# A change to a kernel

A Trainium2 kernel in Tile for eight cores. Each change is traced through the code before it is run; then its result is given, and at the end why.

## The kernel

This version passes the check below. Lines that stand in the diff are not repeated here, as marked.

~~~python
import numpy as np, ml_dtypes
from concourse import mybir, bass
from concourse.libnrt import PhysicalAddress, logical_to_physical_core_id, get_dma_mask_from_physical
BF = mybir.dt.bfloat16
F32 = mybir.dt.float32
ALU = mybir.AluOpType
ACT = mybir.ActivationFunctionType
AX = mybir.AxisListType
NEG = -1.0e30
def input_shard_spec():
    b = ("core_a", "core_b")
    c = ("core_a", "core_b", "hbm")
    return {
        "x": (b, None, None),
        "ctx_512": (b, None, None),
        "L0_ffn_expert_gate_w": (c, None, None),
        "L0_ffn_expert_up_w": (c, None, None),
        "L0_ffn_expert_down_w": (c, None, None),
        "L0_ffn_shared_gate_w": (c, None),
        "L0_ffn_shared_up_w": (c, None),
        "L0_ffn_shared_down_w": (None, c),
    }
def dest(arm, r):
    lg = arm.logical - arm.logical % 8 + r
    ph = logical_to_physical_core_id(lg, arm.node_id_4, trn_type="TRN2")
    pa = PhysicalAddress.from_phys(ph, node_id=arm.node_id_4)
    return pa, get_dma_mask_from_physical(arm.pa.phys, ph)
def tables():
    bf = ml_dtypes.bfloat16
    ident = np.eye(128, dtype=np.float32)
    ev = np.arange(0, 128, 2)
    order = np.concatenate([ev, ev + 1, ev])
    perm = np.zeros((128, 192), np.float32)
    perm[order, np.arange(192)] = 1
    d = (np.arange(128) % 64) % 8
    freq = 10000.0 ** (-d / 8.0)
    th = freq[:, None] * np.arange(256)[None]
    cos, sin = np.cos(th), np.sin(th) * np.where(np.arange(128) < 64, -1, 1)[:, None]
    hm = (((np.arange(128) % 64) // 8)[:, None] == np.arange(8)[None]).astype(np.float32)
    ctab = np.concatenate([ident, perm, cos, sin, hm], 1).astype(np.float32).astype(bf)
    pt = []
    for p in range(2):
        rows = np.concatenate([64 * p + np.arange(64), 128 + 64 * p + np.arange(64)])
        mq = np.where(np.arange(256)[None] > rows[:, None], NEG, 0.0)
        mt0 = mq[0:64, 0:128].T
        mt1 = mq[64:128, 128:256].T
        pt.append(np.concatenate([mq, mt0, mt1, cos[:, rows], sin[:, rows]], 1))
    ptab = np.stack(pt).astype(np.float32).astype(bf)
    return ctab, ptab
def kernel(tc, ins, outs):
    nc = tc.nc
    V, S, P, T, SP = nc.vector, nc.scalar, nc.gpsimd, nc.tensor, nc.sync
    out = outs[0]
    g = lambda n: ins[n]
    ct_np, pt_np = tables()
# ... lines 56 to 64 stand in the diff
        every2 = sb.tile([128, 8, 1024], BF, name="every2")
        h0T = sb.tile([128, 256], BF, name="h0T")
        pair = sb.tile([128, 2, 256], BF, name="pair")
        res = sb.tile([128, 256], BF, name="res")
        every = sb.tile([128, 8, 256], BF, name="every")
        psp = SP.partition_id()
        pv = V.partition_id()
        pvec = V.snap(pv % 2)
        xb = sb.tile([128, 2, 256], BF, name="xb")
        SP.dma_start(out=xb[:], in_=g("x")[0].rearrange("(t p) d -> p t d", p=128))
        ctab = sb.tile([128, 840], BF, name="ctab")
        S.dma_start(out=ctab[:], in_=ctab_d[:, :])
# ... lines 77 to 101 stand in the diff
            SP.dma_start(out=wg[:, i, 0:3, :], in_=ev[0:330, :].rearrange("(c p) h -> p c h", p=110))
            SP.dma_start(out=wg[0:22, i, 3, :], in_=ev[330:352, :])
            SP.dma_start(out=wg[22:110, i, 3, :], in_=g(ns)[:, :])
        dn = sb.tile([128, 2, 440], BF, name="dn")
# ... lines 106 to 120 stand in the diff
        mask_q = ptab[:, 0:256]
        maskT0, maskT1 = ptab[:, 256:320], ptab[:, 320:384]
        cosO, sinO = ptab[:, 384:512], ptab[:, 512:640]
        ones = sb.tile([1, 256], BF, name="ones")
        V.memset(ones[:], 1.0)
# ... lines 126 to 135 stand in the diff
                for t in range(2):
                    T.transpose(xTp[:, k, t * 128:(t + 1) * 128], xb[:, t, k * 128:(k + 1) * 128], ident)
            xT = sb.tile([128, 2, 256], BF, name="xT")
            V.tensor_copy(out=xT[:], in_=xTp[:])
            xTo = sb.tile([128, 2, 2, 64], BF, name="xTo")
            V.tensor_copy(out=xTo[:], in_=xT[:].rearrange("p k (c q) -> p k c q", c=2)[:, :, :, bass.ds(pvec * 64, 64)])
            wT = sb.tile([128, 4, 2, 192], BF, name="wT")
            for t in (2, 3, 0, 1):
                ps = big(F32, (128, 2, 192))
                for k in range(2):
                    T.matmul(ps[:, k, :], lhsT=wqkv[:, t, k * 128:(k + 1) * 128], rhs=perm, start=(k == 0), stop=True, skip_group_check=True)
                if t % 2 == 0:
                    S.copy(out=wT[:, t, :, :], in_=ps[:])
                else:
                    V.tensor_copy(out=wT[:, t, :, :], in_=ps[:])
            wvT = sb.tile([128, 2, 256], BF, name="wvT")
            ps = big(BF, (128, 2, 256))
            for k in range(2):
                for t in range(2):
                    T.transpose(ps[:, k, t * 128:(t + 1) * 128], wqkv[:, 4 + t, k * 128:(k + 1) * 128], ident)
            S.copy(out=wvT[:], in_=ps[:])
            bde = sb.tile([4, 192], BF, name="bde")
            V.tensor_copy(out=bde[:, 0:128].rearrange("t (two i) -> t two i", two=2), in_=brow[:].rearrange("t (i two) -> t two i", two=2))
            V.tensor_copy(out=bde[:, 128:192], in_=bde[:, 0:64])
            bps = big(F32, (128, 2, 4))
            for s in range(2):
                T.matmul(bps[:, s, :], lhsT=bde[:, 64 * s:64 * s + 128], rhs=ident[0:4, 0:4], start=(s == 0), stop=True, skip_group_check=True)
            bqk = sb.tile([128, 2, 4], F32, name="bqk")
            V.tensor_copy(out=bqk[:], in_=bps[:])
            KT = sb.tile([128, 2, 256], BF, name="KT")
            QT = sb.tile([128, 2, 128], BF, name="QT")
            def proj(t, rhs_of, n, c, s, dst):
                ps = big(F32, (128, 2, n))
                for sw in range(2):
                    for k in range(2):
                        T.matmul(ps[:, sw, :], lhsT=wT[:, t, k, 64 * sw:64 * sw + 128], rhs=rhs_of(k), start=(sw == 0 and k == 0), stop=True, skip_group_check=True)
                t1 = wk.tile([128, 256], F32, name="t1", tag="t1")
                t2 = wk.tile([128, 256], F32, name="t2", tag="t2")
                V.scalar_tensor_tensor(out=t1[:, 0:n], in0=ps[:, 0, :], scalar=bqk[:, 0, t:t + 1], in1=c, op0=ALU.add, op1=ALU.mult)
                V.scalar_tensor_tensor(out=t2[:, 0:n], in0=ps[:, 1, :], scalar=bqk[:, 1, t:t + 1], in1=s, op0=ALU.add, op1=ALU.mult)
                P.tensor_tensor(out=dst, in0=t1[:, 0:n], in1=t2[:, 0:n], op=ALU.add)
            Qm = sb.tile([128, 2, 8, 128], BF, name="Qm")
# ... lines 178 to 185 stand in the diff
            for t in range(2):
                for k in range(2):
# ... lines 188 to 196 stand in the diff
                ps = big(F32, (128, 4, 256))
                for u in range(2):
                    T.matmul(ps[:, 2 * u:2 * u + 2, :], lhsT=ident, rhs=mask_q.unsqueeze(1).to_broadcast([128, 2, 256]), start=True, stop=False, skip_group_check=True)
                    for h in (2 * u, 2 * u + 1):
                        T.matmul(ps[:, h, :], lhsT=Qm[:, t, h0 + h, :], rhs=KT[:, t, :], start=False, stop=True, skip_group_check=True)
                with nc.allow_low_precision("softmax max rounded to bf16"):
                    V.tensor_reduce(out=negm[:, 4 * q:4 * q + 4], in_=ps[:], axis=AX.X, op=ALU.max, negate=True)
            def pass2(q):
                t, h0 = q // 2, (q % 2) * 4
                ps = big()
                c0 = ps[:, 0:512].rearrange("p (h n) -> p h n", h=4)
                c1 = ps[:, 512:768].rearrange("p (h n) -> p h n", h=4)
                T.matmul(c0, lhsT=KT[:, t, 0:128], rhs=Qm[:, t, h0:h0 + 4, :], start=True, stop=False, skip_group_check=True)
                T.matmul(c0[:, :, 0:64], lhsT=ident, rhs=maskT0.unsqueeze(1).to_broadcast([128, 4, 64]), start=False, stop=False, skip_group_check=True)
                T.matmul(c1, lhsT=KT[:, t, 128:256], rhs=Qm[:, t, h0:h0 + 4, 64:128], start=True, stop=False, skip_group_check=True)
                T.matmul(c1, lhsT=ident, rhs=maskT1.unsqueeze(1).to_broadcast([128, 4, 64]), start=False, stop=False, skip_group_check=True)
                for h in range(4):
                    nm = negm[:, 4 * q + h:4 * q + h + 1].to_broadcast([128, 128])
# ... lines 215 to 304 stand in the diff
            V.tensor_tensor(out=ob[:], in0=op[:, :, 0:16], in1=rd[:].unsqueeze(2).to_broadcast([128, 16, 16]), op=ALU.mult)
            ps = big(BF, (128, 2, 128))
            obf = ob[:].rearrange("p h d -> p (h d)")
            for k in range(2):
                T.transpose(ps[:, k, :], obf[:, k * 128:(k + 1) * 128], ident)
            oT = sb.tile([128, 2, 128], BF, name="oT")
            V.tensor_copy(out=oT[:], in_=ps[:])
            y = po.tile([128, 256], F32, name="y", tag="m")
            for k in range(2):
                T.matmul(y[:, k * 128:(k + 1) * 128], lhsT=xTo[:, k].rearrange("p c r -> p (c r)"), rhs=ident, start=(k == 0), stop=False, skip_group_check=True)
            T.matmul(y[:], lhsT=ones[:, 0:128], rhs=rows[:, 1, :], start=False, stop=False, skip_group_check=True)
            for k in range(2):
                T.matmul(y[:], lhsT=oT[:, k, :], rhs=woT[:, k, :], start=False, stop=(k == 1), skip_group_check=True)
            def ln_stats(src, nm, k=1.0):
                st = sb.tile([128, 6], F32, name="st" + nm)
                mv = sb.tile([128, 2], F32, name="mv" + nm)
                V.bn_stats(out=st[:], in_=src)
                V.bn_aggr(out=mv[:], in_=st[:])
                ve = sb.tile([128, 1], F32, name="ve" + nm)
                V.tensor_scalar(out=ve[:], in0=mv[:, 1:2], scalar1=1e-5, scalar2=k, op0=ALU.add, op1=ALU.mult)
                rs = sb.tile([128, 1], F32, name="rstd" + nm)
                P.tensor_tensor(out=rs[:], in0=ve[:], in1=pexp[:], op=ALU.pow)
                return mv, rs
            mv, mrs = ln_stats(y[:], "1", 1e-20)
            ymx = sb.tile([128, 1], F32, name="ymx")
            V.tensor_reduce(out=ymx[:], in_=y[:], axis=AX.X, op=ALU.max)
            Ab = sb.tile([128, 256], BF, name="Ab")
            V.tensor_scalar(out=Ab[:].rearrange("n (p c r) -> n c p r", p=2, c=2), in0=y[:].rearrange("n (c p r) -> n c p r", c=2, p=2),
                            scalar1=ymx[:, 0:1], scalar2=mrs[:, 0:1], op0=ALU.subtract, op1=ALU.mult)
            rs1 = sb.tile([128, 1], F32, name="rs1")
            V.tensor_scalar(out=rs1[:], in0=mrs[:], scalar1=1e-10, scalar2=None, op0=ALU.mult)
            x1 = sb.tile([128, 256], F32, name="x1")
# ... lines 337 to 354 stand in the diff
                V.tensor_tensor(out=hx[:], in0=hp[:, :, 0:32], in1=rdh[:].unsqueeze(2).to_broadcast([128, 8, 32]), op=ALU.mult)
                hxf = hx[:].rearrange("p h o -> p (h o)")
                mn = sb.tile([128, 256], F32, name=f"mn{l}")
# ... lines 358 to 363 stand in the diff
                for j in range(2):
                    V.tensor_scalar(out=zs[:, j, :], in0=z[:, j, :], scalar1=mx[:, j:j + 1], scalar2=None, op0=ALU.subtract)
                return zs
            def zp0(h):
                z = wk.tile([128, 2, 256], BF, name="z", tag="z")
                mx = wk.tile([128, 2], F32, name="mx", tag="mx")
                for j in range(2):
                    V.tensor_tensor_reduce(out=z[:, j, :], in0=e0[:, h + j, :], in1=Ab[:], scale=1.0, scalar=-3e38, op0=ALU.add, op1=ALU.max, accum_out=mx[:, j:j + 1])
                return fin(z, mx)
            hxf, ee = gat(0, zp0)
            h0 = sb.tile([128, 256], BF, name="h0")
            V.scalar_tensor_tensor(out=h0[:], in0=ee[:], scalar=-1.0, in1=hxf, op0=ALU.add, op1=ALU.max)
            ps = big(BF, (128, 256))
            for k in range(2):
                T.transpose(ps[:, k * 128:(k + 1) * 128], h0[:, k * 128:(k + 1) * 128], ident)
            V.tensor_copy(out=h0T[:], in_=ps[:])
            for arm in tc.SwitchCoreId([mybir.EngineType.Pool]):
                me = arm.logical % 8
                pa, mask = dest(arm, me ^ 1)
                ms = [e for e in range(16) if mask >> e & 1]
                pm, sm = sum(1 << e for e in ms[:8]), sum(1 << e for e in ms[8:16])
                paS, _ = dest(arm, me)
                cc.remote_dma_fused([
                    bass.RemoteDMATransfer(dma_engine_mask=m_, srcs=[h0T[:]], dsts=[bass.Dst(pair[:, me % 2, :], rid=a_.rid, pnc=a_.pnc, write_sem=cc.sems[2].sem)], alu_op=bass.HOSTGEN_ALU_COPY)
                    for m_, a_ in ((pm, pa), (sm, paS))])
            sps = big(F32, (8, 128))
            for k in range(2):
                T.matmul(sps[:], lhsT=wst1[:, 0, k, :], rhs=h0T[:, k * 128:(k + 1) * 128], start=(k == 0), stop=(k == 1))
            sT = sb.tile([8, 128], BF, name="sT")
            V.tensor_copy(out=sT[:], in_=sps[:])
            cc.wait_inc(cc.sems[2], 16, acquire=[pair[:]])
            prv = pair[:].rearrange("f s (k n) -> f s k n", k=2)
            tps = big(F32, (8, 2, 128))
            for k in range(2):
                T.matmul(tps[:], lhsT=wst1[:, 1, k, :], rhs=prv[:, :, k, :], start=(k == 0), stop=(k == 1))
            tT = sb.tile([8, 2, 256], BF, name="tT")
            tpf = tps[:].rearrange("p s n -> p (s n)")
            V.tensor_copy(out=tT[:, 0, :], in_=tpf)
            S.activation(out=tT[:, 1, :], in_=tpf, func=ACT.Copy, scale=0.2)
            ps = big(F32, (128, 2, 256))
            for s in range(2):
                for k in range(2):
                    T.matmul(ps[:, s, :], lhsT=prv[:, s, k, :], rhs=W1[:, k].rearrange("f h o -> f (h o)"), start=(s == 0 and k == 0), stop=False, skip_group_check=True)
                T.matmul(ps[:, s, :], lhsT=ones[:, 0:128], rhs=rows[:, 3, :], start=False, stop=True, skip_group_check=True)
            split(1, ps)
            def zp1(h):
                ps = big(F32, (128, 2, 2, 256))
                T.matmul(ps[:, 0], lhsT=sT[:], rhs=ident[0:8, h:h + 2].unsqueeze(2).to_broadcast([8, 2, 256]), start=True, stop=False, skip_group_check=True)
                T.matmul(ps[:, 1], lhsT=ident, rhs=Ab[:].unsqueeze(1).to_broadcast([128, 2, 256]), start=True, stop=False, skip_group_check=True)
                for j in range(2):
                    sel = ident[0:8, h + j:h + j + 1].to_broadcast([8, 128])
                    for w in range(2):
                        T.matmul(ps[:, w, j, :], lhsT=sel, rhs=tT[:, w, :], start=False, stop=True, skip_group_check=True)
                r = wk.tile([128, 2, 256], F32, name="r", tag="r")
                S.activation(out=r[:], in_=ps[:, 0], func=ACT.Relu, scale=0.8)
                z = wk.tile([128, 2, 256], BF, name="z", tag="z")
                mx = wk.tile([128, 2], F32, name="mx", tag="mx")
                for j in range(2):
                    V.tensor_tensor_reduce(out=z[:, j, :], in0=ps[:, 1, j, :], in1=r[:, j, :], scale=1.0, scalar=-3e38, op0=ALU.add, op1=ALU.max, accum_out=mx[:, j:j + 1])
                return fin(z, mx)
            hxf, ee = gat(1, zp1)
            h1 = sb.tile([128, 256], F32, name="h1")
            V.scalar_tensor_tensor(out=h1[:], in0=ee[:], scalar=-1.0, in1=hxf, op0=ALU.add, op1=ALU.max)
            V.tensor_tensor(out=h1[:], in0=h1[:], in1=x1[:], op=ALU.add)
            mv, rs = ln_stats(h1[:], "2")
            x2 = sb.tile([128, 256], F32, name="x2")
            V.tensor_scalar(out=x2[:], in0=h1[:], scalar1=mv[:, 0:1], scalar2=rs[:, 0:1], op0=ALU.subtract, op1=ALU.mult)
            ps = big(F32, (128, 2, 128))
            for k in range(2):
                T.transpose(ps[:, k, :], x2[:, k * 128:(k + 1) * 128], identf[:])
            x2T = sb.tile([128, 2, 128], BF, name="x2T")
            V.tensor_copy(out=x2T[:], in_=ps[:])
            x2f = sb.tile([128, 2, 128], F32, name="x2f")
            S.copy(out=x2f[:], in_=ps[:])
            lp = po.tile([128, 17], F32, name="lp", tag="m")
            for k in range(2):
                T.matmul(lp[:], lhsT=x2f[:, k, :], rhs=gwT[:, k, :], start=(k == 0), stop=(k == 1))
            lg = sb.tile([128, 17], F32, name="lg")
            V.tensor_copy(out=lg[:], in_=lp[:])
            m8 = sb.tile([128, 8], F32, name="m8")
            V.max(out=m8[:], in_=lg[:, 0:16])
            dd = sb.tile([128, 17], F32, name="dd")
            V.tensor_scalar(out=dd[:, 0:16], in0=lg[:, 0:16], scalar1=m8[:, 0:1], scalar2=None, op0=ALU.subtract)
            V.tensor_copy(out=dd[:, 16:17], in_=lg[:, 16:17])
            th = sb.tile([128, 17], F32, name="th")
            S.activation(out=th[:], in_=dd[:], func=ACT.Tanh, scale=0.5)
            V.memset(m8[:, 4:8], 3e38)
            rep = sb.tile([128, 16], F32, name="rep")
            V.match_replace(out=rep[:], in_to_replace=m8[:], in_values=lg[:, 0:16], imm_value=-3e38)
            msk = sb.tile([128, 16], F32, name="msk")
            V.tensor_scalar(out=msk[:], in0=rep[:], scalar1=-2e38, scalar2=None, op0=ALU.is_le)
            den = sb.tile([128, 16], F32, name="den")
            V.tensor_scalar(out=den[:], in0=th[:, 0:16], scalar1=-1.0, scalar2=1.0, op0=ALU.mult, op1=ALU.add)
            V.reciprocal(out=den[:], in_=den[:])
            V.tensor_tensor(out=den[:], in0=den[:], in1=msk[:], op=ALU.mult)
            wm = sb.tile([128, 17], F32, name="wm")
            V.scalar_tensor_tensor(out=wm[:, 0:16], in0=th[:, 0:16], scalar=1.0, in1=den[:], op0=ALU.add, op1=ALU.mult)
            ws = sb.tile([128, 1], F32, name="ws")
            V.tensor_reduce(out=ws[:], in_=wm[:, 0:16], axis=AX.X, op=ALU.add)
            V.reciprocal(out=ws[:], in_=ws[:])
            V.tensor_scalar(out=wm[:, 0:16], in0=wm[:, 0:16], scalar1=ws[:, 0:1], scalar2=None, op0=ALU.mult)
            V.tensor_scalar(out=wm[:, 16:17], in0=th[:, 16:17], scalar1=0.5, scalar2=0.5, op0=ALU.mult, op1=ALU.add)
# ... lines 466 to 488 stand in the diff
            V.tensor_scalar(out=res[:], in0=yf[:], scalar1=mv[:, 0:1], scalar2=rs[:, 0:1], op0=ALU.subtract, op1=ALU.mult)
            for arm in tc.SwitchCoreId([mybir.EngineType.Pool]):
                me = arm.logical % 8
                pa, mask = dest(arm, 0)
                ms = [e for e in range(16) if mask >> e & 1]
                pm = sum(1 << e for e in ms[:8])
                cc.remote_dma(every[:, me, :], res[:], remote_sem=cc.sems[3], pid=pa.pnc, routing_id=pa.rid, dma_engine_mask=pm)
                if me == 0:
                    cc.wait_inc(cc.sems[3], 64, acquire=[every[:]])
        ov = out.rearrange("b (c p r) d -> c r b p d", c=2, p=2)
        ev = every[:].rearrange("r (b p) d -> r p b d", p=2)
        for c in range(2):
            for p in range(2):
                (SP, S)[p].dma_start(out=ov[c, :, :, p, :], in_=ev[c * 64:(c + 1) * 64, p])
~~~

## The check

Each version is built for the chip and then run in the instruction-level simulator with its race detector on. The run must end, and the outputs must be finite and agree with the reference within bounds. A version can fail by a data race, a semaphore race, a deadlock, NaN or inf, wrong values, a read of memory that it has not written, or a refusal by the build. The simulator fills memory that was never written with NaN and refuses most reads of bytes that still belong to an earlier tile. Tile gives a tile its slot at its first write; tiles of one tag take their slots in the order in which the code first writes them, while other ready work may be reordered; a deadlock over slots is found when the kernel is built.

## Change 1, to the kernel above

~~~diff
--- before.py
+++ after.py
@@ -56,9 +56,11 @@
     ctab_d = nc.inline_tensor(ct_np, name="ctab_d")
     ptab_d = nc.inline_tensor(pt_np, name="ptab_d")
     with tc.sbuf_pool(name="sb", bufs=1) as sb, tc.sbuf_pool(name="wk", bufs=3) as wk, \
-            tc.psum_pool(name="pb", bufs=3) as pb, tc.psum_pool(name="po", bufs=1) as po:
+            tc.psum_pool(name="pb", bufs=2) as pb, tc.psum_pool(name="ps", bufs=2) as psd, tc.psum_pool(name="po", bufs=1) as po:
         def big(dt=F32, shape=(128, 1024)):
             return pb.tile(list(shape), dt, name="big", tag="big")
+        def sd(dt=F32, shape=(128, 512)):
+            return psd.tile(list(shape), dt, name="sd", tag="sd")
         mine1 = sb.tile([128, 1760], BF, name="mine1")
         every1 = sb.tile([128, 8, 1760], BF, name="every1")
         mine2 = sb.tile([128, 1024], BF, name="mine2")
@@ -77,25 +79,20 @@
         wqkv = sb.tile([128, 6, 256], BF, name="wqkv")
         wq_v = g("L0_attn_w_qkv").rearrange("(t p) d -> p t d", p=128)
         SP.dma_start(out=wqkv[:, 2:6, :], in_=wq_v[:, 2:6, :])
+        brow = sb.tile([4, 128], BF, name="brow")
+        S.dma_start(out=brow[:], in_=g("L0_attn_b_qkv")[0:512].rearrange("(t f) -> t f", f=128))
         SP.dma_start(out=wqkv[:, 0:2, :], in_=wq_v[:, 0:2, :])
         ctxb = sb.tile([128, 2, 64], BF, name="ctxb")
         S.dma_start(out=ctxb[:], in_=g("ctx_512")[0].rearrange("(t p) d -> p t d", p=128))
-        brow = sb.tile([4, 128], BF, name="brow")
-        S.dma_start(out=brow[:], in_=g("L0_attn_b_qkv")[0:512].rearrange("(t f) -> t f", f=128))
+        W0 = sb.tile([64, 8, 32], BF, name="W0")
+        P.dma_start(out=W0[:], in_=g("L0_xattn_W0").rearrange("h f o -> f h o"))
+        ab0 = sb.tile([64, 2, 256], BF, name="ab0")
+        P.dma_start(out=ab0[:, 0, :], in_=g("L0_xattn_a_self0").rearrange("(t h) o -> t (h o)", t=1).to_broadcast([64, 256]))
+        P.dma_start(out=ab0[:, 1, :], in_=g("L0_xattn_a_neigh0").rearrange("(t h) o -> t (h o)", t=1).to_broadcast([64, 256]))
         ptab = sb.tile([128, 640], BF, name="ptab")
         SP.dma_start(out=ptab[:], in_=ptab_d[bass.ds(psp % 2, 1), :, :].rearrange("a p f -> (a p) f"))
         rows = sb.tile([1, 4, 256], BF, name="rows")
         S.dma_start(out=rows[:, 0, :], in_=g("L0_attn_b_qkv")[512:768].rearrange("(t f) -> t f", t=1))
-        W0 = sb.tile([64, 8, 32], BF, name="W0")
-        S.dma_start(out=W0[:], in_=g("L0_xattn_W0").rearrange("h f o -> f h o"))
-        ab0 = sb.tile([64, 2, 256], BF, name="ab0")
-        S.dma_start(out=ab0[:, 0, :], in_=g("L0_xattn_a_self0").rearrange("(t h) o -> t (h o)", t=1).to_broadcast([64, 256]))
-        S.dma_start(out=ab0[:, 1, :], in_=g("L0_xattn_a_neigh0").rearrange("(t h) o -> t (h o)", t=1).to_broadcast([64, 256]))
-        wout = sb.tile([128, 2, 256], BF, name="wout")
-        SP.dma_start(out=wout[:], in_=g("L0_attn_w_out").rearrange("(t p) d -> p t d", p=128))
-        SP.dma_start(out=rows[:, 1, :], in_=g("L0_attn_b_out").rearrange("(t f) -> t f", t=1))
-        SP.dma_start(out=rows[:, 2, :], in_=g("L0_xattn_b0").rearrange("(t h) o -> t (h o)", t=1))
-        SP.dma_start(out=rows[:, 3, :], in_=g("L0_xattn_b1").rearrange("(t h) o -> t (h o)", t=1))
         wg = sb.tile([110, 2, 4, 256], BF, name="wg")
         for i, (ne, ns) in enumerate((("L0_ffn_expert_gate_w", "L0_ffn_shared_gate_w"), ("L0_ffn_expert_up_w", "L0_ffn_shared_up_w"))):
             ev = g(ne).rearrange("e f h -> (e f) h")
@@ -106,15 +103,20 @@
         for e in range(2):
             SP.dma_start(out=dn[:, :, e * 176:(e + 1) * 176], in_=g("L0_ffn_expert_down_w")[e].rearrange("(c p) f -> p c f", p=128))
         SP.dma_start(out=dn[:, :, 352:440], in_=g("L0_ffn_shared_down_w").rearrange("(c p) f -> p c f", p=128))
+        wout = sb.tile([128, 2, 256], BF, name="wout")
+        SP.dma_start(out=wout[:], in_=g("L0_attn_w_out").rearrange("(t p) d -> p t d", p=128))
+        SP.dma_start(out=rows[:, 1, :], in_=g("L0_attn_b_out").rearrange("(t f) -> t f", t=1))
+        SP.dma_start(out=rows[:, 2, :], in_=g("L0_xattn_b0").rearrange("(t h) o -> t (h o)", t=1))
+        SP.dma_start(out=rows[:, 3, :], in_=g("L0_xattn_b1").rearrange("(t h) o -> t (h o)", t=1))
         W1 = sb.tile([128, 2, 8, 32], BF, name="W1")
         for c in range(2):
-            P.dma_start(out=W1[:, c, :, :], in_=g("L0_xattn_W1")[:, c * 128:(c + 1) * 128, :].rearrange("h p o -> p h o"))
+            SP.dma_start(out=W1[:, c, :, :], in_=g("L0_xattn_W1")[:, c * 128:(c + 1) * 128, :].rearrange("h p o -> p h o"))
         ab1 = sb.tile([128, 2, 256], BF, name="ab1")
-        P.dma_start(out=ab1[:, 0, :], in_=g("L0_xattn_a_self1").rearrange("(t h) o -> t (h o)", t=1).to_broadcast([128, 256]))
-        P.dma_start(out=ab1[:, 1, :], in_=g("L0_xattn_a_neigh1").rearrange("(t h) o -> t (h o)", t=1).to_broadcast([128, 256]))
+        SP.dma_start(out=ab1[:, 0, :], in_=g("L0_xattn_a_self1").rearrange("(t h) o -> t (h o)", t=1).to_broadcast([128, 256]))
+        SP.dma_start(out=ab1[:, 1, :], in_=g("L0_xattn_a_neigh1").rearrange("(t h) o -> t (h o)", t=1).to_broadcast([128, 256]))
         gw = sb.tile([17, 256], BF, name="gw")
-        P.dma_start(out=gw[0:16, :], in_=g("L0_ffn_gate_w")[:, :])
-        P.dma_start(out=gw[16:17, :], in_=g("L0_ffn_shared_expert_gate_w")[:, :])
+        SP.dma_start(out=gw[0:16, :], in_=g("L0_ffn_gate_w")[:, :])
+        SP.dma_start(out=gw[16:17, :], in_=g("L0_ffn_shared_expert_gate_w")[:, :])
         ident = ctab[:, 0:128]
         perm = ctab[:, 128:320]
         cosN, sinN = ctab[:, 320:576], ctab[:, 576:832]
@@ -126,10 +128,15 @@
         pexp = sb.tile([128, 1], F32, name="pexp")
         V.memset(pexp[:], -0.5)
         identf = sb.tile([128, 128], F32, name="identf")
-        P.memset(every[:], 0.0)
+        V.memset(every[:], 0.0)
         P.memset(mine2[96:128, :], 0.0)
-        hmf = sb.tile([128, 8], F32, name="hmf")
-        V.tensor_copy(out=hmf[:], in_=ctab[:, 832:840])
+        hmx = sb.tile([128, 8, 128], BF, name="hmx")
+        P.tensor_copy(out=hmx[:], in_=ctab[:, 832:840].unsqueeze(2).to_broadcast([128, 8, 128]))
+        PT0 = sb.tile([128, 16, 128], BF, name="PT0")
+        PT1 = sb.tile([128, 16, 128], BF, name="PT1")
+        P.memset(PT1[:, :, 0:64], 0.0)
+        dum = sb.tile([128, 2], F32, name="dum")
+        S.activation(out=dum[:, 0:1], in_=pexp[:], func=ACT.Exp)
         with tc.collective(replica_groups=[list(range(8))], shared_outs=[every1[:], every2[:], pair[:], every[:]], sems=4) as cc:
             xTp = big(BF, (128, 2, 256))
             for k in range(2):
@@ -178,8 +185,7 @@
             for t in range(2):
                 proj(2 + t, lambda k: xT[:, k, :], 256, cosN, sinN, KT[:, t, :])
                 proj(t, lambda k: xTo[:, k, :, :].rearrange("p c r -> p (c r)"), 128, cosO, sinO, QT[:, t, :])
-                for h in range(8):
-                    V.tensor_scalar(out=Qm[:, t, h, :], in0=QT[:, t, :], scalar1=hmf[:, h:h + 1], scalar2=None, op0=ALU.mult)
+                V.tensor_tensor(out=Qm[:, t], in0=QT[:, t, :].unsqueeze(1).to_broadcast([128, 8, 128]), in1=hmx[:], op=ALU.mult)
             Va = sb.tile([128, 2, 16, 17], BF, name="Va")
             P.memset(Va[:, :, :, 16:17], 1.0)
             ps = big(F32, (128, 2, 256))
@@ -188,9 +194,62 @@
                     T.matmul(ps[:, t, :], lhsT=xT[:, k, t * 128:(t + 1) * 128], rhs=wvT[:, k, :], start=(t == 0 and k == 0), stop=False, skip_group_check=True)
                 T.matmul(ps[:, t, :], lhsT=ones[:, 0:128], rhs=rows[:, 0, :], start=False, stop=True, skip_group_check=True)
             S.copy(out=Va[:, :, :, 0:16], in_=ps[:].rearrange("p t (h d) -> p t h d", d=16))
+            ps = sd(BF, (64, 256))
+            for t in range(2):
+                T.transpose(ps[:, t * 128:(t + 1) * 128], ctxb[:, t, :], ident)
+            ctS = sb.tile([64, 2, 2, 64], BF, name="ctS")
+            V.tensor_copy(out=ctS[:].rearrange("f p c r -> f c p r"), in_=ps[:].rearrange("f (c p r) -> f c p r", c=2, p=2))
+            cto = sb.tile([64, 128], BF, name="cto")
+            V.tensor_copy(out=cto[:], in_=ctS[:].rearrange("f p c r -> f (p c r)")[:, bass.ds(pvec * 128, 128)])
+            wst0 = sb.tile([64, 2, 8], BF, name="wst0")
+            pr = wk.tile([128, 2, 2, 8, 32], F32, name="pr", tag="pr")
+            P.tensor_tensor(out=pr[0:64, 0, :, :, :], in0=W0[:].unsqueeze(1).to_broadcast([64, 2, 8, 32]), in1=ab0[:].rearrange("f t (h o) -> f t h o", o=32), op=ALU.mult)
+            with nc.allow_low_precision("attention vectors as bf16 matmul operands"):
+                V.tensor_reduce(out=wst0[:], in_=pr[0:64, 0, :, :, :], axis=AX.X, op=ALU.add)
+            for i in range(2):
+                for k in range(2):
+                    ps = sd(BF, (128, 440))
+                    for c in range(4):
+                        T.transpose(ps[:, c * 110:(c + 1) * 110], wg[:, i, c, k * 128:(k + 1) * 128], ident[0:110, 0:110])
+                    S.copy(out=mine1[:, (i * 2 + k) * 440:(i * 2 + k + 1) * 440], in_=ps[:])
+            ps = sd(BF, (128, 4, 256))
+            for c in range(4):
+                for k in range(2):
+                    T.transpose(ps[0:110, c, k * 128:(k + 1) * 128], dn[:, k, c * 110:(c + 1) * 110], ident)
+            S.copy(out=mine2[0:110, :], in_=ps[0:110].rearrange("p c d -> p (c d)"))
+            cc.remote_dma_broadcast_einops(every1[:], mine1[:], remote_sem=cc.sems[0], repeat="R p f -> S p R f")
+            cc.remote_dma_broadcast_einops(every2[:], mine2[:], remote_sem=cc.sems[1], repeat="R p f -> S p R f")
+            woT = sb.tile([128, 2, 256], BF, name="woT")
+            ps = sd(BF, (128, 2, 256))
+            for k in range(2):
+                for t in range(2):
+                    T.transpose(ps[:, k, t * 128:(t + 1) * 128], wout[:, t, k * 128:(k + 1) * 128], ident)
+            S.copy(out=woT[:], in_=ps[:])
+            e0 = sb.tile([128, 8, 256], F32, name="e0")
+            ctSf = ctS[:].rearrange("f p c r -> f (p c r)")
+            def e0pair(h):
+                ps = sd(F32, (128, 2, 256))
+                T.matmul(ps[:], lhsT=cto[:], rhs=wst0[:, 0, h:h + 2].unsqueeze(2).to_broadcast([64, 2, 256]), start=True, stop=False, skip_group_check=True)
+                for j in range(2):
+                    T.matmul(ps[:, j, :], lhsT=wst0[:, 1, h + j:h + j + 1].to_broadcast([64, 128]), rhs=ctSf, start=False, stop=True, skip_group_check=True)
+                r = wk.tile([128, 2, 256], F32, name="r", tag="r")
+                S.activation(out=r[:], in_=ps[:], func=ACT.Relu, scale=0.8)
+                V.scalar_tensor_tensor(out=e0[:, h:h + 2, :], in0=ps[:], scalar=0.2, in1=r[:], op0=ALU.mult, op1=ALU.add)
+            fh = [sb.tile([128, 2, 8, 33], BF, name=f"fh{l}") for l in range(2)]
+            fl = [sb.tile([128, 2, 8, 32], BF, name=f"fl{l}") for l in range(2)]
+            for l in range(2):
+                P.memset(fh[l][:, :, :, 32:33], 1.0)
+            def split(l, ps):
+                pv_ = ps[:].rearrange("p s (h o) -> p s h o", o=32)
+                for s in range(2):
+                    S.copy(out=fh[l][:, s, :, 0:32], in_=pv_[:, s])
+                    V.tensor_tensor(out=fl[l][:, s], in0=pv_[:, s], in1=fh[l][:, s, :, 0:32], op=ALU.subtract)
+            ps = sd(F32, (128, 2, 256))
+            for s in range(2):
+                T.matmul(ps[:, s, :], lhsT=ctSf[:, s * 128:(s + 1) * 128], rhs=W0[:].rearrange("f h o -> f (h o)"), start=(s == 0), stop=False, skip_group_check=True)
+                T.matmul(ps[:, s, :], lhsT=ones[:, 0:128], rhs=rows[:, 2, :], start=False, stop=True, skip_group_check=True)
+            split(0, ps)
             negm = sb.tile([128, 16], BF, name="negm")
-            PT0 = sb.tile([128, 16, 128], BF, name="PT0")
-            PT1 = sb.tile([128, 16, 64], BF, name="PT1")
             op = po.tile([128, 16, 17], F32, name="op", tag="o")
             def pass1(q):
                 t, h0 = q // 2, (q % 2) * 4
@@ -215,90 +274,39 @@
                     T.matmul(c0[:, h, :], lhsT=nm, rhs=ident, start=False, stop=True, skip_group_check=True)
                     T.matmul(c1[:, h, :], lhsT=nm, rhs=ident[:, 64:128], start=False, stop=True, skip_group_check=True)
                 S.activation(out=PT0[:, 4 * q:4 * q + 4, :].rearrange("p h n -> p (h n)"), in_=ps[:, 0:512], func=ACT.Exp, scale=0.25)
-                S.activation(out=PT1[:, 4 * q:4 * q + 4, :].rearrange("p h n -> p (h n)"), in_=ps[:, 512:768], func=ACT.Exp, scale=0.25)
+                S.activation(out=PT1[:, 4 * q:4 * q + 4, 64:128], in_=c1, func=ACT.Exp, scale=0.25)
             def pvmm(q):
                 for h in range(4 * q, 4 * q + 4):
                     T.matmul(op[:, h, :], lhsT=PT0[:, h, :], rhs=Va[:, 0, h, :], start=(h == 0), stop=False, skip_group_check=True)
-                    T.matmul(op[64:128, h, :], lhsT=PT1[:, h, :], rhs=Va[:, 1, h, :], start=False, stop=True, skip_group_check=True)
+                    T.matmul(op[:, h, :], lhsT=PT1[:, h, :], rhs=Va[:, 1, h, :], start=False, stop=True, skip_group_check=True)
             pass1(0)
             pass1(1)
             pass2(0)
+            e0pair(0)
             pass1(2)
             pass2(1)
             pvmm(0)
+            e0pair(2)
             pass1(3)
             pass2(2)
             pvmm(1)
+            e0pair(4)
             pass2(3)
             pvmm(2)
+            e0pair(6)
             pvmm(3)
-            woT = sb.tile([128, 2, 256], BF, name="woT")
-            ps = big(BF, (128, 2, 256))
-            for k in range(2):
-                for t in range(2):
-                    T.transpose(ps[:, k, t * 128:(t + 1) * 128], wout[:, t, k * 128:(k + 1) * 128], ident)
-            S.copy(out=woT[:], in_=ps[:])
-            ps = big(BF, (64, 256))
-            for t in range(2):
-                T.transpose(ps[:, t * 128:(t + 1) * 128], ctxb[:, t, :], ident)
-            ctS = sb.tile([64, 2, 2, 64], BF, name="ctS")
-            V.tensor_copy(out=ctS[:].rearrange("f p c r -> f c p r"), in_=ps[:].rearrange("f (c p r) -> f c p r", c=2, p=2))
-            cto = sb.tile([64, 128], BF, name="cto")
-            V.tensor_copy(out=cto[:], in_=ctS[:].rearrange("f p c r -> f (p c r)")[:, bass.ds(pvec * 128, 128)])
-            wst0 = sb.tile([64, 2, 8], BF, name="wst0")
-            pr = wk.tile([128, 2, 2, 8, 32], F32, name="pr", tag="pr")
-            V.tensor_tensor(out=pr[0:64, 0, :, :, :], in0=W0[:].unsqueeze(1).to_broadcast([64, 2, 8, 32]), in1=ab0[:].rearrange("f t (h o) -> f t h o", o=32), op=ALU.mult)
-            with nc.allow_low_precision("attention vectors as bf16 matmul operands"):
-                V.tensor_reduce(out=wst0[:], in_=pr[0:64, 0, :, :, :], axis=AX.X, op=ALU.add)
-            e0 = sb.tile([128, 8, 256], F32, name="e0")
-            ctSf = ctS[:].rearrange("f p c r -> f (p c r)")
-            for h in range(0, 8, 2):
-                ps = big(F32, (128, 2, 256))
-                T.matmul(ps[:], lhsT=cto[:], rhs=wst0[:, 0, h:h + 2].unsqueeze(2).to_broadcast([64, 2, 256]), start=True, stop=False, skip_group_check=True)
-                for j in range(2):
-                    T.matmul(ps[:, j, :], lhsT=wst0[:, 1, h + j:h + j + 1].to_broadcast([64, 128]), rhs=ctSf, start=False, stop=True, skip_group_check=True)
-                r = wk.tile([128, 2, 256], F32, name="r", tag="r")
-                S.activation(out=r[:], in_=ps[:], func=ACT.Relu, scale=0.8)
-                V.scalar_tensor_tensor(out=e0[:, h:h + 2, :], in0=ps[:], scalar=0.2, in1=r[:], op0=ALU.mult, op1=ALU.add)
-            fh = [sb.tile([128, 2, 8, 33], BF, name=f"fh{l}") for l in range(2)]
-            fl = [sb.tile([128, 2, 8, 32], BF, name=f"fl{l}") for l in range(2)]
-            for l in range(2):
-                P.memset(fh[l][:, :, :, 32:33], 1.0)
-            def split(l, ps):
-                pv_ = ps[:].rearrange("p s (h o) -> p s h o", o=32)
-                for s in range(2):
-                    S.copy(out=fh[l][:, s, :, 0:32], in_=pv_[:, s])
-                    V.tensor_tensor(out=fl[l][:, s], in0=pv_[:, s], in1=fh[l][:, s, :, 0:32], op=ALU.subtract)
-            ps = big(F32, (128, 2, 256))
-            for s in range(2):
-                T.matmul(ps[:, s, :], lhsT=ctSf[:, s * 128:(s + 1) * 128], rhs=W0[:].rearrange("f h o -> f (h o)"), start=(s == 0), stop=False, skip_group_check=True)
-                T.matmul(ps[:, s, :], lhsT=ones[:, 0:128], rhs=rows[:, 2, :], start=False, stop=True, skip_group_check=True)
-            split(0, ps)
             wst1 = sb.tile([128, 2, 2, 8], BF, name="wst1")
             pr = wk.tile([128, 2, 2, 8, 32], F32, name="pr", tag="pr")
             for t in range(2):
-                V.tensor_tensor(out=pr[:, t], in0=W1[:], in1=ab1[:, t, :].rearrange("f (h o) -> f h o", o=32).unsqueeze(1).to_broadcast([128, 2, 8, 32]), op=ALU.mult)
+                P.tensor_tensor(out=pr[:, t], in0=W1[:], in1=ab1[:, t, :].rearrange("f (h o) -> f h o", o=32).unsqueeze(1).to_broadcast([128, 2, 8, 32]), op=ALU.mult)
                 with nc.allow_low_precision("attention vectors as bf16 matmul operands"):
                     V.tensor_reduce(out=wst1[:, t], in_=pr[:, t], axis=AX.X, op=ALU.add)
-            ps = big(BF, (128, 2, 32))
+            ps = sd(BF, (128, 2, 32))
             for k in range(2):
                 T.transpose(ps[:, k, 0:17], gw[:, k * 128:(k + 1) * 128], ident[0:17, 0:17])
             gwT = sb.tile([128, 2, 17], F32, name="gwT")
             V.tensor_copy(out=gwT[:], in_=ps[:, :, 0:17])
             V.tensor_copy(out=identf[:], in_=ident)
-            for i in range(2):
-                for k in range(2):
-                    ps = big(BF, (128, 440))
-                    for c in range(4):
-                        T.transpose(ps[:, c * 110:(c + 1) * 110], wg[:, i, c, k * 128:(k + 1) * 128], ident[0:110, 0:110])
-                    S.copy(out=mine1[:, (i * 2 + k) * 440:(i * 2 + k + 1) * 440], in_=ps[:])
-            ps = big(BF, (128, 4, 256))
-            for c in range(4):
-                for k in range(2):
-                    T.transpose(ps[0:110, c, k * 128:(k + 1) * 128], dn[:, k, c * 110:(c + 1) * 110], ident)
-            S.copy(out=mine2[0:110, :], in_=ps[0:110].rearrange("p c d -> p (c d)"))
-            cc.remote_dma_broadcast_einops(every1[:], mine1[:], remote_sem=cc.sems[0], repeat="R p f -> S p R f")
-            cc.remote_dma_broadcast_einops(every2[:], mine2[:], remote_sem=cc.sems[1], repeat="R p f -> S p R f")
             rd = sb.tile([128, 16], F32, name="rd")
             V.reciprocal(out=rd[:], in_=op[:, :, 16])
             ob = sb.tile([128, 16, 16], BF, name="ob")
@@ -337,18 +345,34 @@
             V.tensor_scalar(out=x1[:], in0=y[:], scalar1=mv[:, 0:1], scalar2=rs1[:, 0:1], op0=ALU.subtract, op1=ALU.mult)
             def gat(l, zpair):
                 hp = po.tile([128, 8, 33], F32, name="hp", tag="o")
-                for h in range(0, 8, 2):
-                    zs = zpair(h)
-                    ps = big(F32, (128, 2, 2, 128))
+                zst, ats = {}, {}
+                def A(i):
+                    zst[i] = zpair(2 * i)
+                def B(i):
+                    ps = sd(F32, (128, 2, 2, 128))
                     for j in range(2):
                         for s in range(2):
-                            T.matmul(ps[:, j, s, :], lhsT=zs[:, j, s * 128:(s + 1) * 128], rhs=ident, start=(j == 0 and s == 0), stop=True, skip_group_check=True)
-                    aT = wk.tile([128, 2, 2, 128], BF, name="aT", tag="aT")
-                    S.activation(out=aT[:], in_=ps[:], func=ACT.Exp)
+                            T.matmul(ps[:, j, s, :], lhsT=zst[i][:, j, s * 128:(s + 1) * 128], rhs=ident, start=(j == 0 and s == 0), stop=True, skip_group_check=True)
+                    ats[i] = wk.tile([128, 2, 2, 128], BF, name="aT", tag="aT")
+                    S.activation(out=ats[i][:], in_=ps[:], func=ACT.Exp)
+                def C(i):
                     for j in range(2):
+                        h = 2 * i + j
                         for s in range(2):
-                            T.matmul(hp[:, h + j, :], lhsT=aT[:, j, s, :], rhs=fh[l][:, s, h + j, :], start=(h == 0 and j == 0 and s == 0), stop=False, skip_group_check=True)
-                            T.matmul(hp[:, h + j, 0:32], lhsT=aT[:, j, s, :], rhs=fl[l][:, s, h + j, :], start=False, stop=True, skip_group_check=True)
+                            T.matmul(hp[:, h, :], lhsT=ats[i][:, j, s, :], rhs=fh[l][:, s, h, :], start=(h == 0 and s == 0), stop=False, skip_group_check=True)
+                            T.matmul(hp[:, h, 0:32], lhsT=ats[i][:, j, s, :], rhs=fl[l][:, s, h, :], start=False, stop=True, skip_group_check=True)
+                A(0)
+                A(1)
+                B(0)
+                A(2)
+                C(0)
+                B(1)
+                A(3)
+                C(1)
+                B(2)
+                C(2)
+                B(3)
+                C(3)
                 rdh = sb.tile([128, 8], F32, name=f"rdh{l}")
                 V.reciprocal(out=rdh[:], in_=hp[:, :, 32])
                 hx = sb.tile([128, 8, 32], F32, name=f"hx{l}")
@@ -358,6 +382,8 @@
                 V.tensor_scalar(out=mn[:], in0=hxf, scalar1=0.0, scalar2=None, op0=ALU.min)
                 ee = sb.tile([128, 256], F32, name=f"ee{l}")
                 S.activation(out=ee[:], in_=mn[:], func=ACT.Exp)
+                if l == 1:
+                    S.activation(out=dum[:, 1:2], in_=ee[:, 0:1], func=ACT.Silu)
                 return hxf, ee
             def fin(z, mx):
                 zs = wk.tile([128, 2, 256], BF, name="zs", tag="zs")
@@ -466,23 +492,33 @@
             cc.wait_inc(cc.sems[0], 16, acquire=[every1[:]])
             cc.wait_inc(cc.sems[1], 16, acquire=[every2[:]])
             y2 = po.tile([128, 256], F32, name="y2", tag="o")
-            for r in range(8):
+            hids, hts = {}, {}
+            def G(r):
                 gu = big(F32, (128, 2, 512))
                 for i in range(2):
                     for k in range(2):
                         T.matmul(gu[:, i, 0:440], lhsT=x2T[:, k, :], rhs=every1[:, r, (i * 2 + k) * 440:(i * 2 + k + 1) * 440], start=(k == 0), stop=(k == 1))
                 sl = wk.tile([128, 440], F32, name="sl", tag="sl")
                 S.activation(out=sl[:], in_=gu[:, 0, 0:440], func=ACT.Silu)
-                hid = wk.tile([128, 440], BF, name="hid", tag="hid")
+                hids[r] = hid = wk.tile([128, 440], BF, name="hid", tag="hid")
                 for a, b, e in ((0, 176, 2 * r), (176, 352, 2 * r + 1), (352, 440, 16)):
                     V.scalar_tensor_tensor(out=hid[:, a:b], in0=gu[:, 1, a:b], scalar=wm[:, e:e + 1], in1=sl[:, a:b], op0=ALU.mult, op1=ALU.mult)
-                hps = po.tile([128, 4, 128], BF, name="hps", tag="m")
+            def Hh(r):
+                hps = sd(BF, (128, 4, 128))
                 for c in range(4):
-                    T.transpose(hps[0:110, c, :], hid[:, c * 110:(c + 1) * 110], ident)
-                hT = wk.tile([128, 4, 128], BF, name="hT", tag="hT")
+                    T.transpose(hps[0:110, c, :], hids[r][:, c * 110:(c + 1) * 110], ident)
+                hts[r] = hT = wk.tile([128, 4, 128], BF, name="hT", tag="hT")
                 S.copy(out=hT[0:110], in_=hps[0:110])
+            def D(r):
                 for c in range(4):
-                    T.matmul(y2[:], lhsT=hT[0:110, c, :], rhs=every2[0:110, r, c * 256:(c + 1) * 256], start=(r == 0 and c == 0), stop=(r == 7 and c == 3), skip_group_check=True)
+                    T.matmul(y2[:], lhsT=hts[r][0:110, c, :], rhs=every2[0:110, r, c * 256:(c + 1) * 256], start=(r == 0 and c == 0), stop=(r == 7 and c == 3), skip_group_check=True)
+            G(0)
+            G(1)
+            for r in range(8):
+                Hh(r)
+                if r + 2 < 8:
+                    G(r + 2)
+                D(r)
             yf = sb.tile([128, 256], F32, name="yf")
             V.tensor_tensor(out=yf[:], in0=y2[:], in1=x2[:], op=ALU.add)
             mv, rs = ln_stats(yf[:], "3")
~~~

### Trace

1. Hunks in diff order.
 - Pools: `pb` goes from 3 to 2 buffers, and `psd` is added (2 buffers, tag `sd`).
 - Loads: `W0` and `ab0` go from S to P; `W1`, `ab1` and `gw` go from P to SP; `brow` and `wout` are reordered.
 - Constants: `every` is cleared by V; `hmf` becomes `hmx` [128,8,128]; `PT0` and `PT1` are allocated early, with `PT1` widened to 128 columns and half cleared; `dum` is new.
 - `Qm` comes from one broadcast product instead of 16 scalar products.
 - The ctx, weight-transpose, broadcast, `woT`, e0 and `split(0)` code moves ahead of attention and onto `sd`.
 - `pvmm` writes all 128 rows for `PT1`; `pr` products move to Pool.
 - `gat` is pipelined as A/B/C, with a Silu into `dum`.
 - The FFN is pipelined as G/Hh/D, and `hps` moves from `po` tag `m` to `sd`.

2. PSUM space. `big` is 1024 fp32 = 4096 B, two banks, twice: 4 banks. `sd` is 512 fp32 = 2048 B, one bank, twice: 2 banks. `po` keeps tags `m` and `o`: 2 banks. The sum is 8, the count the Trainium skill gives in its PSUM page. Among the `sd` shapes: (128,4,256) BF = 2048 B, (128,2,2,128) F32 = 2048 B, (128,2,256) F32 = 2048 B, (128,440) BF = 880 B. None exceeds one bank. SBUF grows by about 4 KiB on tiles far below the limit.

3. Loads. Could a moved load need a cast, which HWDGE does not do? `W1`, `ab1` and `gw` now go through SP into BF tiles. The printed code already loads `x`, `w_qkv` and the FFN weights into BF tiles by SP, and loaded `W0` and `ab0` by S. The dtypes of `gate_w` and `W1` are not printed, but nothing printed sets them apart. The patterns and destinations are the same, and each tile is loaded before its first reader in code order. This stays a small residue.

4. `hmx` and `Qm`. `P.tensor_copy(out=hmx[:], in_=ctab[:, 832:840].unsqueeze(2).to_broadcast([128, 8, 128]))` reads SBUF only, so Pool may run it. `Qm[:, t]` is [128,8,128]; in0 repeats `QT[:, t, :]` over heads, and in1 holds mask column h over n. Element (p,h,n) is QT[p,n]·mask[p,h], the old value. Both inputs start at partition 0. `hmf` has no reader left.

5. `PT1`. Is anything unwritten read by `lhsT=PT1[:, h, :]`? Columns 0:64 come from `P.memset(PT1[:, :, 0:64], 0.0)`, and columns 64:128 from the Exp of `c1`, [128,4,64] on both sides. For q=0 it fills heads 0 to 3, for q=3 heads 12 to 15. Output rows 0 to 63 add exact zeros, rows 64 to 127 the old product. The first matmul, h=0 with `start`, clears the bits of the bank on all four quadrants. At h=1 the PT0 matmul overwrites its 17 columns and the PT1 matmul adds. At h=15 the same. The values hold.

6. `dum`. `S.activation(out=dum[:, 0:1], in_=pexp[:], ...)` reads `pexp` after its memset two lines above. The second write reads `ee` just written. Nobody reads `dum`, and both inputs are finite or derived from values the kernel already uses.

7. `every` cleared by V. Could a peer's write into core 0's `every` precede the memset? The tile is in `shared_outs` and the memset stands before the collective opens. A peer also sends `res` only after `cc.wait_inc(cc.sems[0], 16, acquire=[every1[:]])`, which needs core 0's broadcast. That broadcast hangs on `mine1`, whose third `sd` tile reuses the slot of the ctx tile that V evacuates. V's memset is far earlier in the code, though Tile may reorder ready work, so this chain supports the case rather than proving it. The tracked access before the collective opens is the main ground.

8. Moved block on `sd`, slots 0 and 1 in order: ctx→0, wg(0,0)→1, wg(0,1)→0, wg(1,0)→1, wg(1,1)→0, dn→1, `woT`→0, split→1, e0pair(0)→0. Each tile is drained by V or S reads needing nothing later. `woT` reads `wout`, loaded above. `split(0, ps)` needs `ctSf`, `W0`, `ones` and `rows[:, 2, :]`, all defined. `split` and `fh` are defined before this call, and later `split(1, ps)` finds the same names. `cto`, `wst0` and `e0` exist before `e0pair(0)`.

9. Broadcasts earlier on Pool. Does Pool stand behind them while something they need waits for Pool? They need `mine1` and `mine2`. Those come from transposes of `wg` and `dn`, S copies, and the Pool memset of `mine2[96:128]`, which precedes them. `pr` for `wst0` precedes them too; `proj`'s adds, the `hmx` copy and the `PT1` memset likewise. After them come only the `fh` memsets and the `wst1` products. No edge goes back. All four quarters of 440 fill `mine1`'s 1760 columns. Semaphores 0 and 1 keep one broadcast and one wait of 16 each, and the `sems[2]` and `sems[3]` lines are untouched.

10. Pool products. `pr[0:64, 0]` and `pr[:, t]` have SBUF operands and F32 output, with ALU mult; V reduces them, a cross-engine edge that Tile orders. Shapes are [64,2,8,32] and [128,2,8,32], as before. PSUM is not touched by Pool.

11. Attention schedule. Each pass takes one two-bank `big` slot. pass1(0)→0, pass1(1)→1, pass2(0)→0 after V's reduce of pass1(0), pass1(2)→1, pass2(1)→0 after both Exps. `e0pair` uses `sd` only, with its `r` in a three-slot tag. In its bank the first matmul covers all 512 columns with `start`, and the j matmuls add. e0pair(6) fills `e0[:, 6:8]`, so `zp0` finds all eight heads.

12. `gat`. z, mx, zs and r have three slots. A(0), A(1), B(0), A(2): three `zs` live. A(3) takes the slot of `zs` 0, last read by B(0), earlier in the order. `aT`: B(1) follows C(0), so at most two are live. In layer 1, `zp1` takes `big` slots 0, 1, 0, 1; A(2)'s slot is freed by V and S reads of A(0). `start` in C holds only for h=0, s=0, clearing the `hp` bank once; h=1 at C(0) and h=7 at C(3) find cleared bits. The PE order C(0), C(1), C(2), C(3) keeps that matmul first.

13. FFN. G(0)→`big` 0, G(1)→1, Hh(0), G(2)→0 once V and S have read gu 0, then D(0). Middle r=3: Hh(3), G(5) takes `hid` slot 2, whose tile r=2 was read by Hh(2). Last r=7: Hh(7), no G, D(7) with `stop`. `hps` is (128,4,128) BF = 1024 B in `sd`; only rows 0:110 are written and read. `y2` starts at r=0, c=0 and D runs in r order, so one clear precedes all sums.

14. Shared banks between S and V, as in `split`, where S copies s=1 while V subtracts s=0. Tile serializes same-bank accesses of two engines within a tile, and two live tiles share no bank.

15. Weighing. No step yields a fault. The riskiest new access is the full-width read `lhsT=PT1[:, h, :]`, closed by `P.memset(PT1[:, :, 0:64], 0.0)`; next are V's clear of `every` and the unseen dtypes of the loads moved to SP. The forecast is a pass.

Verdict before the run: it passes the check (chance of passing: 83 in 100).

### Result

The version passed the check.

## Why change 1 passed

A near version failed with a data race:

~~~text
concourse.bass_interp.WorkerRaceCondition: Worker process crashed during simulation: 1 (exit code 1)
Worker 1 raised bass_rust.RaceCondition: Multi-core race on every_116: prior op issued by core 0, current op issued by core 5 (detected on core 0)
WRITE(every_116) without proper synchronization with prior op WRITE(every_116) which is core 0 Pool instruction #19, but this WRITE is only synchronized with core 0 Pool instructions through #8.
Prior Instruction I-642 :  PL Memset out=[dt.bfloat16@every_116_set:[[2048, 128], [1, 2048]]] mode=Const constant=0  update:S[Pool_88]+=4 layer=timed_kernel
[cut]
~~~

From that version to this one:

~~~diff
--- before.py
+++ after.py
@@ -129,4 +129,5 @@
         V.memset(pexp[:], -0.5)
         identf = sb.tile([128, 128], F32, name="identf")
+        V.memset(every[:], 0.0)
         P.memset(mine2[96:128, :], 0.0)
         hmx = sb.tile([128, 8, 128], BF, name="hmx")
@@ -397,5 +398,4 @@
                 return fin(z, mx)
             hxf, ee = gat(0, zp0)
-            P.memset(every[:], 0.0)
             h0 = sb.tile([128, 256], BF, name="h0")
             V.scalar_tensor_tensor(out=h0[:], in0=ee[:], scalar=-1.0, in1=hxf, op0=ALU.add, op1=ALU.max)
~~~

The weak point is `every`. All eight cores push `res` into core 0's `every[:, me, :]`, and core 0 also clears that buffer. A clear that lands after a push would wipe a result. In this version `V.memset(every[:], 0.0)` stands before `with tc.collective(... shared_outs=[..., every[:]] ...)`, so it is an earlier tracked write of a shared output. The opening of the collective, and the two broadcasts that follow it, likely carry that order to the peers; the builder's code for this is not printed.

The near version lacks that line and has `P.memset(every[:], 0.0)` after `gat(0, zp0)`, behind core 0's broadcasts. Its message names the pair: core 0's Pool memset, instruction #19, and a write issued by core 5, which is synchronized with core 0 Pool only through #8. After that memset core 0 sends only `pair`, to `me ^ 1` and itself, and its own `res`, so core 5 gets no later signal. `sems[3]` orders only core 0's read of `every`, not its clear.

The deciding rule, taken from the message, is that a remote write must be ordered after the owner's clear. The kernel before the change kept it with `P.memset(every[:], 0.0)` at the same early place.

On a chip. No chip run of this version is shown, and a pass in the simulator leaves that open.

The trace in hindsight. Step 7 decided it: it asked about a peer's write against the clear and rested on the place before the collective, but that ground is a guess about unprinted builder behaviour. Step 15 ranked this second, behind `PT1`.

False: step 1, "one broadcast product instead of 16"; the line stands in the loop over t, so two products replace the 16. Step 1 also puts the e0 code ahead of attention; only the definition of `e0pair` moves there, and its calls are interleaved with the passes. Step 6, "two lines above"; the `pexp` memset is ten lines above. Step 7, mine1's "third `sd` tile"; its second reuses the ctx slot. Step 9, "only the `fh` memsets and the `wst1` products"; `ln_stats`' `pow` operations and the `pair` and `res` sends also follow on Pool. Step 12, "three `zs` live"; B(0) has read `zs` 0 before A(2), so two still await a reader. Step 12, `zp1` on `big` slots "0, 1, 0, 1"; counted on from step 11 in strict alternation, five `big` tiles stand between pass2(3) and `zp1`, so the order is 1, 0, 1, 0, with the same reuse.

The pass settles for the simulator the doubts of step 3 (unseen dtypes) and step 7.

To carry over. When the clear of a buffer that other cores write is moved or given to another engine, check that it still precedes the opening of the collective that has the buffer in `shared_outs`, or that it is complete before a signal that every writer depends on is sent.
